# Ordering of the TensorE tower matmuls against ScalarE's reads of the shared PSUM bank YD, in the software-pipelined DLRM/CIN kernel

A Trainium2 kernel in raw Bass, reviewed for correctness before it was run.

## The reference

~~~python
import numpy as np
import jax
import jax.numpy as jnp
def _softmax(x, axis=-1):
    return jax.nn.softmax(x, axis=axis)
def _gelu(x):
    return jax.nn.gelu(x, approximate=True)
def _silu(x):
    return jax.nn.silu(x)
def _sigmoid(x):
    return jax.nn.sigmoid(x)
def _layernorm(x, axis=-1, eps=1e-05):
    m = jnp.mean(x, axis=axis, keepdims=True)
    v = jnp.var(x, axis=axis, keepdims=True)
    return (x - m) / jnp.sqrt(v + eps)
def _scatter_add(tgt, idx, src, axis=0):
    return tgt.at[idx].add(src)
def _segment_sum(src, seg, n):
    return jax.ops.segment_sum(src, seg, n)
kernel_name = 'mk_dlrm_tower_d1_rec_r8_147a77'
def setup_inputs(seed: int=0):
    np.random.seed(seed)
    _w = jnp.asarray
    def _rec_inputs():
        import jax
        import jax.numpy as jnp
        _tk = jax.random.key(seed)
        dense_ctx = jax.random.normal(jax.random.fold_in(_tk, 190), (512, 16), jnp.float32)
        ids = jnp.stack([jax.random.randint(jax.random.fold_in(_tk, 200 + f), (512,), 0, v, jnp.int32) for f, v in enumerate([1250, 1250, 12500, 1000, 12500, 1250, 12500, 1000, 1250, 1250, 1250, 12500, 12500, 1250, 12500, 12500])], axis=1)
        tbl_0 = 0.05 * jax.random.normal(jax.random.fold_in(_tk, 500 + 0), (1250, 256), jnp.float32)
        tbl_1 = 0.05 * jax.random.normal(jax.random.fold_in(_tk, 500 + 1), (1250, 256), jnp.float32)
        tbl_2 = 0.05 * jax.random.normal(jax.random.fold_in(_tk, 500 + 2), (12500, 256), jnp.float32)
        tbl_3 = 0.05 * jax.random.normal(jax.random.fold_in(_tk, 500 + 3), (1000, 256), jnp.float32)
        tbl_4 = 0.05 * jax.random.normal(jax.random.fold_in(_tk, 500 + 4), (12500, 256), jnp.float32)
        tbl_5 = 0.05 * jax.random.normal(jax.random.fold_in(_tk, 500 + 5), (1250, 256), jnp.float32)
        tbl_6 = 0.05 * jax.random.normal(jax.random.fold_in(_tk, 500 + 6), (12500, 256), jnp.float32)
        tbl_7 = 0.05 * jax.random.normal(jax.random.fold_in(_tk, 500 + 7), (1000, 256), jnp.float32)
        tbl_8 = 0.05 * jax.random.normal(jax.random.fold_in(_tk, 500 + 8), (1250, 256), jnp.float32)
        tbl_9 = 0.05 * jax.random.normal(jax.random.fold_in(_tk, 500 + 9), (1250, 256), jnp.float32)
        tbl_10 = 0.05 * jax.random.normal(jax.random.fold_in(_tk, 500 + 10), (1250, 256), jnp.float32)
        tbl_11 = 0.05 * jax.random.normal(jax.random.fold_in(_tk, 500 + 11), (12500, 256), jnp.float32)
        tbl_12 = 0.05 * jax.random.normal(jax.random.fold_in(_tk, 500 + 12), (12500, 256), jnp.float32)
        tbl_13 = 0.05 * jax.random.normal(jax.random.fold_in(_tk, 500 + 13), (1250, 256), jnp.float32)
        tbl_14 = 0.05 * jax.random.normal(jax.random.fold_in(_tk, 500 + 14), (12500, 256), jnp.float32)
        tbl_15 = 0.05 * jax.random.normal(jax.random.fold_in(_tk, 500 + 15), (12500, 256), jnp.float32)
        _rk = jax.random.fold_in(_tk, 7)
        W_top1 = 0.125 * jax.random.normal(jax.random.fold_in(_tk, 801), (64, 512), jnp.float32)
        W_top2 = 0.0441942 * jax.random.normal(jax.random.fold_in(_tk, 802), (512, 256), jnp.float32)
        W_top3 = 0.0625 * jax.random.normal(jax.random.fold_in(_tk, 803), (256, 1), jnp.float32)
        b_top1 = jnp.zeros((512,), jnp.float32)
        b_top2 = jnp.zeros((256,), jnp.float32)
        return (dense_ctx, ids, tbl_0, tbl_1, tbl_2, tbl_3, tbl_4, tbl_5, tbl_6, tbl_7, tbl_8, tbl_9, tbl_10, tbl_11, tbl_12, tbl_13, tbl_14, tbl_15, W_top1, b_top1, W_top2, b_top2, W_top3)
    dense_ctx, ids, tbl_0, tbl_1, tbl_2, tbl_3, tbl_4, tbl_5, tbl_6, tbl_7, tbl_8, tbl_9, tbl_10, tbl_11, tbl_12, tbl_13, tbl_14, tbl_15, W_top1, b_top1, W_top2, b_top2, W_top3 = _rec_inputs()
    def _L0_rec_setup():
        import jax, jax.numpy as jnp
        import numpy as np
        B, F, E = (512, 16, 256)
        N_LAYERS = 3
        key = jax.random.key(seed)
        k1, k2, k3 = jax.random.split(key, 3)
        x = jax.random.normal(k1, (B, F, E), dtype=jnp.float32)
        Ws = jax.random.normal(k2, (N_LAYERS, F, F * F), dtype=jnp.float32) * 0.05
        bs = jax.random.normal(k3, (N_LAYERS, F), dtype=jnp.float32) * 0.05
        return {'x': x, 'Ws': Ws, 'bs': bs}
    _L0_rec_all = _L0_rec_setup()
    _L0_rec_in = {k: v for k, v in _L0_rec_all.items() if k in ('Ws', 'bs')}
    del _L0_rec_all
    return {'dense_ctx': dense_ctx, 'ids': ids, 'tbl_0': tbl_0, 'tbl_1': tbl_1, 'tbl_2': tbl_2, 'tbl_3': tbl_3, 'tbl_4': tbl_4, 'tbl_5': tbl_5, 'tbl_6': tbl_6, 'tbl_7': tbl_7, 'tbl_8': tbl_8, 'tbl_9': tbl_9, 'tbl_10': tbl_10, 'tbl_11': tbl_11, 'tbl_12': tbl_12, 'tbl_13': tbl_13, 'tbl_14': tbl_14, 'tbl_15': tbl_15, 'W_top1': W_top1, 'b_top1': b_top1, 'W_top2': W_top2, 'b_top2': b_top2, 'W_top3': W_top3, 'L0_rec_Ws': _L0_rec_in['Ws'], 'L0_rec_bs': _L0_rec_in['bs']}
def reference(dense_ctx, ids, tbl_0, tbl_1, tbl_2, tbl_3, tbl_4, tbl_5, tbl_6, tbl_7, tbl_8, tbl_9, tbl_10, tbl_11, tbl_12, tbl_13, tbl_14, tbl_15, W_top1, b_top1, W_top2, b_top2, W_top3, L0_rec_Ws, L0_rec_bs):
    import jax
    import jax.numpy as jnp
    def _L0_rec_ref(x, Ws, bs):
        import jax, jax.numpy as jnp
        import numpy as np
        B, F, E = (512, 16, 256)
        N_LAYERS = 3
        B_, F_, E_ = x.shape
        n_layers = Ws.shape[0]
        xk = x
        outs = []
        for i in range(n_layers):
            z = jnp.einsum('bfe,bge->bfge', x, xk).reshape(B_, F_ * F_, E_)
            z = jnp.swapaxes(z, 1, 2)
            z = jnp.einsum('bcl,oc->bol', z, Ws[i]) + bs[i][None, :, None]
            z = jax.nn.relu(z)
            z = jnp.sum(z, axis=-1)
            outs.append(z)
            xk = jnp.broadcast_to(z[:, :, None], (B_, F_, E_))
        return jnp.concatenate(outs, axis=1)
    e = jnp.stack([tbl_0[ids[:, 0]], tbl_1[ids[:, 1]], tbl_2[ids[:, 2]], tbl_3[ids[:, 3]], tbl_4[ids[:, 4]], tbl_5[ids[:, 5]], tbl_6[ids[:, 6]], tbl_7[ids[:, 7]], tbl_8[ids[:, 8]], tbl_9[ids[:, 9]], tbl_10[ids[:, 10]], tbl_11[ids[:, 11]], tbl_12[ids[:, 12]], tbl_13[ids[:, 13]], tbl_14[ids[:, 14]], tbl_15[ids[:, 15]]], axis=1)
    z = _L0_rec_ref(e, L0_rec_Ws, L0_rec_bs)
    z = z.reshape(z.shape[0], -1)
    h = jnp.concatenate([z, dense_ctx], axis=1)
    h = jnp.maximum(h @ W_top1 + b_top1, 0.0)
    h = jnp.maximum(h @ W_top2 + b_top2, 0.0)
    y = h @ W_top3
    return y
_drawn_inputs = setup_inputs
def setup_inputs(seed=0):
    import zlib
    import numpy as np
    out = dict(_drawn_inputs(seed))
    spreads = {'b_top1': (0.0, 2.0), 'b_top2': (0.0, 2.0)}
    factors = {'dense_ctx': 8.0}
    for name, (base, spread) in spreads.items():
        noise = np.random.default_rng([zlib.crc32(name.encode()), seed]).standard_normal(out[name].shape)
        drawn = base * np.exp(spread * noise) if base else spread * noise
        out[name] = jnp.asarray(drawn.astype(out[name].dtype))
    for name, factor in factors.items():
        out[name] = (out[name] * factor).astype(out[name].dtype)
    return out
~~~

## The kernel before

This version failed with a data race:

~~~text
PsumBankConflict: PSUM bank conflict (core 0): PE WRITE(YD) and the earlier Activation READ(YD) both use PSUM bank 6, partitions 0-31, and nothing orders them: the earlier instruction is Activation instruction #101 and engine PE is only synchronized with Activation instructions through #100. Two engines may not access one 2048-byte PSUM bank within the same 32-partition quadrant at the same time, reads included and whether or not their bytes overlap (here partitions 0-127 on Activation and 0-127 on PE): the bank is one single-ported RAM per partition and the hardware does not arbitrate. On trn2 the NEFF runs to completion and NRT reports TRAINIUM_NC_ERROR_TYPE_PSUM_COLLISION (NRT_EXEC_COMPLETED_WITH_ERR, code 1004), a colliding read can return corrupted data and a colliding Activation or DVE write is mostly dropped; measured for every pairing of a PE write, an Activation read or write and a DVE read or write in one block, clean across quadrants and across banks. Order the two with a semaphore wait, or put them on different banks. (neuron-cc's scheduler fences such pairs, in a pass concourse does not run; Tile serializes the accesses to each PSUM bank.)
Prior Instruction I-622 : ACT Activation wait:S[u_ready]>=8 out=[dt.float32@U_set+896:[[2432, 128], [192, 2], [1, 64]]] in=[dt.float32@YD_set:[[512, 128], [1, 128]], 0, 1, 0] func=ActivationFunctionType.Copy  update:S[u_read]++1
[cut]
~~~

~~~python
from contextlib import ExitStack
import numpy as np
import concourse.bass as bass
from concourse import mybir
F32 = mybir.dt.float32
I32 = mybir.dt.int32
ACT = mybir.ActivationFunctionType
AX = mybir.AxisListType
ALU = mybir.AluOpType
B, F, E = 512, 16, 256
P = 128
GB = P // F
NT = 4
UB = NT * GB
NU = B // UB
NV = 2
NPR = 3
EH = 64
NC = E // EH
NQ = 2
HB = UB // NQ
HC = P
CB = 2
SB = NQ * CB
NJ = 4
TR = P // NJ
PAIRS = F * (F - 1) // 2
COLS = PAIRS + F
YC = CB * COLS
NS = NU + 1
H1, H2 = 512, 256
HC1, HC2 = H1 // P, H2 // P
ROWS = 96
KROWS = ROWS + F + 1
VOCAB = [1250, 1250, 12500, 1000, 12500, 1250, 12500, 1000, 1250, 1250, 1250, 12500, 12500, 1250,
         12500, 12500]
FIRST_PAIR = {8: 0, 4: 64, 2: 96, 1: 112}
ROOT_HALF = float(np.sqrt(np.float32(0.5)))
POOL_FIRST = 2
POOL_ROWS = {8: 5, 9: 5, 10: 5, 11: 5, 12: 5, 13: 5, NU - 1: 8}
STAGES = [(s, l) for s in range(NU + 1) for l in range(2) if 0 <= s - l < NU]
ACT_SHARE = {(NU - 2, 0): 2, (NU - 1, 1): 2, (NU, 1): 2, (NU - 3, 1): 0, (NU - 2, 1): 0}
FOLDS = [(NU - 3, 1), (NU - 2, 1)]
DVE_SUMS = [(NU - 2, 0), (NU - 1, 1), (NU, 1)]
ACT_SUMS = STAGES[:STAGES.index((NU - 4, 0))] + [
    (NU - 4, 0), (NU - 3, 0), (NU - 2, 0), (NU - 4, 1), (NU - 1, 0), (NU - 1, 1), (NU, 1)]
PIECES = [(NU - 2, 0), (NU - 2, 1), (NU - 1, 0), (NU - 1, 1), (NU, None)]
PIECE_BLOCKS = [(0, SB), (SB, 2 * SB), (0, CB), (CB, 2 * SB), (SB, 2 * SB)]
PC = 4
NK = NU // PC
PW = PC * UB
LAST = NK - 1
FLOW = 2
FIRST = 7
LOOP = range(3, FIRST)
TOWER_LOOP = range(FIRST, NU - 1)
def pool_rows(n):
    return POOL_ROWS.get(n, 4) if n >= POOL_FIRST else 0
def act_share(half):
    return ACT_SHARE.get(half, SB)
def build(nc, table, ids, vocab, ident, mask_g, spread, sel, w0, w1l, w2l, b0row, bias,
          w1, w2, b2, w3, b2row, w3row, dense, out):
    ctx = ExitStack()
    with ctx:
        def sb(name, shape, dt=F32):
            return ctx.enter_context(nc.sbuf_tensor(name, shape, dt))
        def pb(name, shape):
            return ctx.enter_context(nc.psum_tensor(name, shape, F32))
        def sem(name):
            return ctx.enter_context(nc.semaphore(name))
        ids_sb = sb("ids_sb", [P, B // GB], I32)
        vocab_sb = sb("vocab_sb", [P, 3])
        idf = sb("idf", [P, B // GB])
        idw = sb("idw", [P, B // GB])
        idx = sb("idx", [P, B // GB], I32)
        X = sb("X", [P, NV, NT, E])
        XT = sb("XT", [P, NV, NQ, NC, HC])
        PR = sb("PR", [P, 2, NQ, NC, GB, COLS])
        U = sb("U", [P, (NS + 2) * 2 * SB * F])
        zz = sb("zz", [P, NS + 1, 2 * SB])
        z2 = sb("z2", [P, NU, SB])
        zx = sb("zx", [P, 2 * SB, F])
        prod = sb("prod", [P, NPR, 2 * SB, F, F])
        ident_sb = sb("ident_sb", [P, P])
        mask_g_sb = sb("mask_g_sb", [P, F])
        spread_sb = sb("spread_sb", [P, P])
        sel_sb = sb("sel_sb", [P, P // F, TR])
        w0_sb = sb("w0_sb", [P, NC, TR])
        w1l_sb = sb("w1l_sb", [P, NC, TR])
        w2l_sb = sb("w2l_sb", [P, NC, TR])
        b0row_sb = sb("b0row_sb", [1, TR])
        minus_half = sb("minus_half", [1, CB * F])
        bias_sb = sb("bias_sb", [P, 3])
        floor_sb = sb("floor_sb", [P, 3])
        lifted_sb = sb("lifted_sb", [P, 3])
        bias2 = sb("bias2", [P, 1])
        w1_sb = sb("w1_sb", [KROWS, H1])
        w2_sb = sb("w2_sb", [P, HC1, H2])
        b2_sb = sb("b2_sb", [P, HC2])
        w3_sb = sb("w3_sb", [P, HC2])
        H = sb("H", [KROWS, B])
        h1 = sb("h1", [P, 2, HC1, PW])
        h2 = sb("h2", [P, HC2, PW])
        b2row_sb = sb("b2row_sb", [1, H2])
        ones = sb("ones", [1, PW])
        w3row_sb = sb("w3row_sb", [P, H2])
        weighted = sb("weighted", [P, H2])
        y_last = sb("y_last", [PW, 1])
        y_sb = sb("y_sb", [1, B])
        T = pb("T", [P, 2, NQ, NC, HC])
        Y = pb("Y", [P, 2, 512])
        YD = pb("YD", [P, 512])
        ZB = pb("ZB", [P, 512])
        zb = ZB[:, 0:2 * SB * F].rearrange("q (b g) -> q b g", g=F)
        mask_g_ps = ZB[:, P:P + F]
        ids_in = sem("ids_in")
        vocab_in = sem("vocab_in")
        ident_in = sem("ident_in")
        bias_in = sem("bias_in")
        spread_in = sem("spread_in")
        consts_in = sem("consts_in")
        weights_in = sem("weights_in")
        dense_in = sem("dense_in")
        index_ready = sem("index_ready")
        dve_step = sem("dve_step")
        bias2_ready = sem("bias2_ready")
        floors_ready = sem("floors_ready")
        minus_half_ready = sem("minus_half_ready")
        gathered = [[sem(f"gathered{v}{q}") for q in range(NQ)] for v in range(NV)]
        transposed = sem("transposed")
        xt_ready = sem("xt_ready")
        squared = sem("squared")
        dve_products = sem("dve_products")
        pool_products = sem("pool_products")
        u_ready = sem("u_ready")
        u_read = sem("u_read")
        y_ready = sem("y_ready")
        z0_ready = sem("z0_ready")
        mask_ready = sem("mask_ready")
        zx_ready = sem("zx_ready")
        zb_ready = sem("zb_ready")
        prod_ready = sem("prod_ready")
        act_summed = sem("act_summed")
        dve_summed = sem("dve_summed")
        pool_step = sem("pool_step")
        relu_ready = sem("relu_ready")
        folded = sem("folded")
        fold_summed = sem("fold_summed")
        zeroed = sem("zeroed")
        h_in = sem("h_in")
        selected = sem("selected")
        hidden1 = sem("hidden1")
        hidden2 = sem("hidden2")
        output = sem("output")
        h_ready = sem("h_ready")
        h1_ready = sem("h1_ready")
        h1_dve = sem("h1_dve")
        last_done = sem("last_done")
        h2_ready = sem("h2_ready")
        y_done = sem("y_done")
        stored = sem("stored")
        def wait(eng, s, value):
            if not isinstance(value, int) or value > 0:
                eng.wait_ge(s, value)
        def halves_filled(n):
            return NQ * (n + 1)
        def dve_done(n, h=NQ - 1):
            if isinstance(n, int) and n <= 0:
                return 1 + h if n == 0 else 0
            return NU + 1 + h if isinstance(n, int) and n == NU - 1 else n + 2
        def pool_done(n, h=NQ - 1):
            return n + 1 - POOL_FIRST + (h if isinstance(n, int) and n == NU - 1 else 0)
        def stage_blocks(s):
            return (SB if s == NU else 0), (SB if s == 0 else 2 * SB)
        def outer_done(half, part=0):
            return STAGES.index(half) + 1 + (STAGES.index(half) > STAGES.index((NU - 1, 0))) + part
        def piece(s, part=None):
            return NU - 1 + PIECES.index((s, part)) if isinstance(s, int) and s >= NU - 2 else s + 1
        def piece_blocks(s, part=None):
            return PIECE_BLOCKS[PIECES.index((s, part))] if s >= NU - 2 else stage_blocks(s)
        def wait_sums(eng, half):
            if half in ACT_SUMS:
                eng.wait_ge(act_summed, ACT_SUMS.index(half) + 1)
            if half in DVE_SUMS:
                eng.wait_ge(dve_summed, DVE_SUMS.index(half) + 1)
            if half in FOLDS:
                eng.wait_ge(fold_summed, FOLDS.index(half) + 1)
        def sum_to(half):
            s, l = half
            return zz[:, s + 1, SB:2 * SB] if l == 0 else z2[:, s - 1, :]
        def sums_of(k):
            n0, n1 = PC * k, PC * (k + 1)
            return zz[:, n0:n1, 0:SB], zz[:, n0 + 1:n1 + 1, SB:2 * SB], z2[:, n0:n1, :]
        def stage_u(s):
            return U[:, s * P:(s + 1) * P].rearrange("q (b f) -> q b f", f=F)
        T_bank = [[T[:, p, q, :, :].rearrange("q c n -> q (c n)") for q in range(NQ)]
                  for p in range(2)]
        def zb_of(s, part=None):
            if isinstance(s, int) and s >= NU - 2 and part != 1:
                return T_bank[0][0][:, 0:P].rearrange("q (b g) -> q b g", g=F)
            return zb
        def u_psum(n, l):
            if isinstance(n, int) and n == NU - 1:
                return T_bank[0][1][:, 0:SB * F] if l else YD[:, 4 * P - SB * F:4 * P]
            return YD[:, SB * F * l:SB * F * (l + 1)]
        def hidden1_psum(k, half):
            bank = (YD[:, P:], YD[:, P:]) if k < FLOW else (YD[:, P:], T_bank[1][1]) if k < LAST else \
                (Y[:, 1, :], YD[:, P:])
            return bank[half][:, 0:2 * PW].rearrange("q (c n) -> q c n", n=PW)
        def hidden2_psum(k, c):
            return YD[:, P + PW * c:P + PW * (c + 1)] if k < FLOW else T_bank[1][0][:, PW * c:PW * (c + 1)]
        def output_psum(k):
            return YD[0:1, 3 * P:4 * P] if k < FLOW else T_bank[0][1][0:1, 2 * P:3 * P]
        selected_psum = Y[2 * TR:3 * TR, 0, 0:PW]
        last_psum = T_bank[1][1][:, 2 * PW:2 * PW + H2]
        def h1_of(k, c):
            return h1[:, 1 if k == LAST else 0, c, :]
        def columns(k):
            return slice(PW * k, PW * (k + 1)) if isinstance(k, int) else bass.ds(PW * k, PW)
        block = ctx.enter_context(nc.Block())
        @block.sync
        def _(sp):
            sp.dma_start(ids_sb[:], ids).then_inc(ids_in, 16)
            sp.dma_start(ident_sb[:], ident).then_inc(ident_in, 16)
            sp.dma_start(bias_sb[:], bias).then_inc(bias_in, 16)
            for tile, src in ((w1l_sb, w1l), (w2l_sb, w2l), (w0_sb, w0), (mask_g_sb, mask_g),
                              (b0row_sb, b0row)):
                sp.dma_start(tile[:], src).then_inc(consts_in, 16)
            sp.wait_ge(xt_ready, 1)
            sp.dma_start(spread_sb[:], spread).then_inc(spread_in, 16)
            sp.wait_ge(xt_ready, 2 * NQ)
            for tile, src in ((sel_sb, sel), (w1_sb, w1), (w2_sb, w2), (b2_sb, b2), (w3_sb, w3),
                              (b2row_sb, b2row), (w3row_sb, w3row)):
                sp.dma_start(tile[:], src).then_inc(weights_in, 16)
            sp.dma_start(H[ROWS:KROWS, :], dense).then_inc(dense_in, 16)
            sp.wait_ge(zeroed, 1)
            def to_rows(k, l):
                src = sums_of(k)[l]
                for g in range(P // F):
                    sp.dma_start(H[TR * l:TR * l + F, PW * k + SB * PC * g:PW * k + SB * PC * (g + 1)]
                                 .rearrange("q (n b) -> q n b", b=SB), src[F * g:F * (g + 1), :, :])\
                        .then_inc(h_in, 16)
            for k in range(LAST):
                wait_sums(sp, (PC * (k + 1), 1))
                sp.wait_ge(z0_ready, 2 * PC * (k + 1))
                for l in range(3):
                    to_rows(k, l)
            sp.wait_ge(z0_ready, 2 * NU)
            to_rows(LAST, 0)
            wait_sums(sp, (NU - 1, 0))
            to_rows(LAST, 1)
            sp.wait_ge(y_done, LAST)
            sp.dma_start(out[:, 0:PW * LAST], y_sb[:, 0:PW * LAST]).then_inc(stored, 16)
            sp.wait_ge(last_done, 1)
            sp.dma_start(out[:, PW * LAST:B].rearrange("x (n y) -> (x n) y", y=1), y_last[:]).then_inc(stored, 16)
            sp.wait_ge(stored, 32)
        def multiply(eng, pr, x0, x1, rect):
            h, f0, f1 = rect
            first = FIRST_PAIR[h]
            pr = pr[:, :, first:first + F // 2 * h].rearrange("q n (k f g) -> q n k f g", f=h, g=h)
            if (f0, f1) == (0, h):
                pr = pr.rearrange("q n k f g -> q n k (f g)")
            else:
                pr = pr[:, :, 0, f0:f1, :]
            x0 = x0.rearrange("q (n f x) -> q n f x", f=2 * h, x=1)[:, :, f0:f1, :]
            x1 = x1.rearrange("q (n x g) -> q n x g", g=2 * h, x=1)[:, :, :, h:2 * h]
            shape = [P, x0.shape[1], f1 - f0, h]
            return eng.tensor_tensor(pr, x0.broadcast_to(shape), x1.broadcast_to(shape), ALU.mult)
        def views(n, qs):
            if len(qs) == NQ:
                return (PR[:, n % 2, :, :, :, :].rearrange("q h c b s -> q (h c b) s"),
                        T[:, n % 2, :, :, :].rearrange("q h c n -> q (h c n)"),
                        XT[:, n % NV, :, :, :].rearrange("q h c n -> q (h c n)"))
            h = qs[0]
            return (PR[:, n % 2, h, :, :, :].rearrange("q c b s -> q (c b) s"),
                    T[:, n % 2, h, :, :].rearrange("q c n -> q (c n)"),
                    XT[:, n % NV, h, :, :].rearrange("q c n -> q (c n)"))
        @block.gpsimd
        def _(pool):
            def gather(n):
                wait(pool, transposed, halves_filled(n - NV))
                for g in range(NT):
                    pool.indirect_dma_start(
                        out=X[:, n % NV, g, :], out_offset=None, in_=table,
                        in_offset=bass.IndirectOffsetOnAxis(
                            ap=idx[:, NT * n + g:NT * n + g + 1], axis=0),
                    ).then_inc(gathered[n % NV][g // 2], 16)
            pool.wait_ge(index_ready, 1)
            gather(0)
            pool.wait_ge(index_ready, 2)
            for n in range(1, POOL_FIRST + 2):
                gather(n)
            for n in range(POOL_FIRST, NU):
                wait(pool, y_ready, 2 * (n - 1))
                for qs in ([[0], [1]] if n == NU - 1 else [[0, 1]]):
                    pool.wait_ge(xt_ready, NQ * n + qs[-1] + 1)
                    pr, _, x = views(n, qs)
                    multiply(nc.gpsimd, pr, x, x, (8, 0, pool_rows(n))).then_inc(pool_products, 1)
                if n < NU - 2:
                    gather(n + 2)
            pool.wait_ge(bias_in, 16)
            step = 0
            for s, l in FOLDS:
                b0 = act_share((s, l))
                q = prod[:, s % NPR, SB * l + b0:SB * (l + 1), :, :].rearrange("q b f g -> q b (f g)")
                if (s, l) == FOLDS[0]:
                    pool.wait_ge(prod_ready, outer_done((s, l)))
                    pool.tensor_scalar(q, q, bias_sb[:, l + 1:l + 2], 0.0, ALU.add, ALU.max)\
                        .then_inc(pool_step, 1)
                    step += 1
                    pool.wait_ge(pool_step, step)
                else:
                    pool.wait_ge(relu_ready, FOLDS.index((s, l)))
                pool.tensor_tensor(q[:, :, 0:P], q[:, :, 0:P], q[:, :, P:2 * P], ALU.add)\
                    .then_inc(pool_step, 1)
                step += 1
                pool.wait_ge(pool_step, step)
                pool.tensor_tensor(q[:, :, 0:P // 2], q[:, :, 0:P // 2], q[:, :, P // 2:P], ALU.add)\
                    .then_inc(folded, 1)
        @block.scalar
        def _(act):
            def fill(n, qs=(0, 1)):
                act.wait_ge(transposed, NQ * n + qs[-1] + 1)
                wait(act, dve_products, dve_done(n - NV))
                wait(act, pool_products, pool_done(n - NV))
                wait(act, u_ready, n - NV + 1)
                _, t, x = views(n, qs)
                act.activation(x, t, ACT.Copy).then_inc(xt_ready, len(qs))
            def square(n):
                wait(act, y_ready, 2 * (n - 1))
                act.wait_ge(xt_ready, halves_filled(n))
                pr, _, x = views(n, (0, 1))
                act.activation(pr[:, :, PAIRS:COLS], x.rearrange("q (n f) -> q n f", f=F), ACT.Square,
                               scale=ROOT_HALF).then_inc(squared, 1)
            def read_u(n, ls=(0, 1)):
                at = n * P
                if n == NU - 1:
                    l = ls[0]
                    act.wait_ge(u_ready, NU + l)
                    at += 3 * SB * F * l
                    act.activation(U[:, at:at + SB * F], u_psum(n, l), ACT.Copy).then_inc(u_read, 1)
                    return
                act.wait_ge(u_ready, n + 1 + (n == NU - 2))
                act.activation(U[:, at:at + 3 * P].rearrange("q (k w) -> q k w", k=2)[:, :, 0:SB * F],
                               YD[:, 0:P].rearrange("q (k w) -> q k w", k=2), ACT.Copy)\
                    .then_inc(u_read, 1)
            def sum_y(n, h):
                act.wait_ge(y_ready, 2 * n + h + 1)
                for b in range(CB):
                    y = Y[:, h, b * COLS:(b + 1) * COLS]
                    k = CB * h + b
                    last = act.activation(y, y, ACT.Relu, bias=bias2[:], scale=2.0,
                                          accum_out=zz[:, n, k:k + 1])
                last.then_inc(z0_ready, 1)
            def sum_prod(half, part=None):
                s, l = half
                mine = range(act_share(half))
                act.wait_ge(prod_ready, outer_done(half))
                for b in part or mine:
                    if half == (NU - 1, 0) and b == CB:
                        act.wait_ge(prod_ready, outer_done(half, 1))
                    q = prod[:, s % NPR, SB * l + b, :, :]
                    last = act.activation(q, q, ACT.Relu, bias=bias_sb[:, l + 1:l + 2],
                                          accum_out=sum_to(half)[:, b:b + 1])
                if b == mine[-1]:
                    last.then_inc(act_summed, 1)
            def relu_prod(half):
                s, l = half
                act.wait_ge(prod_ready, outer_done(half))
                q = prod[:, s % NPR, SB * l + act_share(half):SB * (l + 1), :, :]
                act.activation(q, q, ACT.Relu, bias=bias_sb[:, l + 1:l + 2]).then_inc(relu_ready, 1)
            def read_hidden1(k, half):
                act.wait_ge(hidden1, 2 * k + half + 1)
                act.activation(h1[:, 1 if k == LAST else 0, 2 * half:2 * half + 2, :], hidden1_psum(k, half),
                               ACT.Relu).then_inc(h1_ready, 1)
            def read_hidden2(k, c):
                act.wait_ge(hidden2, 2 * k + c + 1)
                act.activation(h2[:, c, :], hidden2_psum(k, c), ACT.Relu, bias=b2_sb[:, c:c + 1])\
                    .then_inc(h2_ready, 1)
            def read_output(k):
                act.wait_ge(output, k + 1)
                act.activation(y_sb[:, columns(k)], output_psum(k), ACT.Copy).then_inc(y_done, 1)
            def read_between(n):
                k, part = (n - FIRST) // PC, (n - FIRST) % PC
                if 0 <= k < FLOW and part >= 1:
                    (read_hidden1(k, 1) if part == 1 else read_hidden2(k, part - 2))
            def read_behind(n):
                k, part = (n - FIRST) // PC, (n - FIRST) % PC
                if 0 <= k < FLOW and part in (0, 3):
                    act.wait_ge(u_ready, n + 1)
                    (read_hidden1(k, 0) if part == 0 else read_output(k))
            act.dma_start(vocab_sb[:], vocab).then_inc(vocab_in, 16)
            fill(0, (0,))
            fill(0, (1,))
            act.wait_ge(bias_in, 16)
            act.wait_ge(bias2_ready, 1)
            for n in range(NU - 1):
                if n >= 1:
                    read_behind(n - 1)
                    read_u(n - 1)
                if n == FIRST:
                    act.wait_ge(weights_in, 16 * 7)
                if n >= 1:
                    sum_y(n - 1, 0)
                if n >= 2:
                    fill(n + 1)
                read_between(n)
                square(n)
                if n == 0:
                    fill(1, (0,))
                    fill(1, (1,))
                if n >= 1:
                    sum_y(n - 1, 1)
                if n == 1:
                    fill(2)
                for half in STAGES:
                    if half[0] == n - 2 and half != (NU - 4, 1):
                        sum_prod(half)
            sum_prod((NU - 4, 1), [0])
            square(NU - 1)
            read_behind(NU - 2)
            read_u(NU - 2)
            read_u(NU - 1, (0,))
            sum_y(NU - 2, 0)
            sum_prod((NU - 4, 1), [1])
            sum_prod((NU - 3, 0), [0])
            sum_y(NU - 2, 1)
            sum_prod((NU - 3, 0), [1, 2, 3])
            sum_prod((NU - 4, 1), [2])
            sum_y(NU - 1, 0)
            sum_prod((NU - 2, 0))
            sum_prod((NU - 4, 1), [3])
            sum_y(NU - 1, 1)
            read_u(NU - 1, (1,))
            relu_prod((NU - 2, 1))
            sum_prod((NU - 1, 0))
            read_hidden1(LAST - 1, 0)
            read_hidden1(LAST - 1, 1)
            sum_prod((NU - 1, 1))
            sum_prod((NU, 1))
            act.wait_ge(selected, 1)
            act.activation(H[2 * TR:3 * TR, columns(LAST)], selected_psum, ACT.Copy).then_inc(h_ready, 1)
            read_hidden2(LAST - 1, 0)
            for c in range(2):
                act.wait_ge(hidden1, 2 * LAST + 1)
                act.activation(h1_of(LAST, c), hidden1_psum(LAST, 0)[:, c, :], ACT.Relu).then_inc(h1_ready, 1)
            read_hidden2(LAST - 1, 1)
            read_output(LAST - 1)
        @block.vector
        def _(dve):
            chain = [0]
            def link(ins):
                chain[0] += 1
                ins.then_inc(dve_step, 1)
                dve.wait_ge(dve_step, chain[0])
            dve.wait_ge(ids_in, 16)
            dve.wait_ge(vocab_in, 16)
            for cols in (slice(0, NT), slice(NT, B // GB)):
                link(dve.tensor_scalar(idw[:, cols], ids_sb[:, cols], 0.0, vocab_sb[:, 0:1], ALU.is_lt,
                                       ALU.mult))
                link(dve.scalar_tensor_tensor(out=idf[:, cols], in0=idw[:, cols],
                                              scalar=vocab_sb[:, 1:2], in1=ids_sb[:, cols],
                                              op0=ALU.add, op1=ALU.add))
                dve.tensor_scalar(idx[:, cols], idf[:, cols], vocab_sb[:, 1:2], vocab_sb[:, 2:3],
                                  ALU.max, ALU.min).then_inc(index_ready, 1)
            dve.memset(minus_half[:], -0.5).then_inc(minus_half_ready, 1)
            dve.memset(ones[:], 1.0).then_inc(minus_half_ready, 1)
            dve.memset(H[0:ROWS, :], 0.0).then_inc(zeroed, 1)
            link(dve.memset(zz[:, 0, SB:2 * SB], 0.0))
            dve.wait_ge(bias_in, 16)
            dve.tensor_scalar(bias2[:], bias_sb[:, 0:1], 2.0, None, ALU.mult)\
                .then_inc(bias2_ready, 1)
            dve.tensor_scalar(floor_sb[:], bias_sb[:], -1.0, None, ALU.mult).then_inc(floors_ready, 1)
            dve.tensor_scalar(lifted_sb[:], bias_sb[:], float(F * F), None, ALU.mult)\
                .then_inc(floors_ready, 1)
            dve.wait_ge(floors_ready, 2)
            def spread_z(s, part=None):
                b0, b1 = piece_blocks(s, part)
                if s < NU and b0 < SB:
                    dve.wait_ge(z0_ready, 2 * s + (1 if b1 == CB else 2))
                if s >= 1 and b1 > SB:
                    wait_sums(dve, (s - 1, 0))
                wait(dve, zb_ready, s if part is None and s < NU else
                     max(piece(*p) for p, (c0, c1) in zip([(NU - 3, None)] + PIECES, [(0, 2 * SB)] + PIECE_BLOCKS)
                         if c0 < b1 and b0 < c1 and piece(*p) < piece(s, part)))
                nb = b1 - b0
                dve.tensor_tensor(
                    zx[:, b0:b1, :],
                    zz[:, s, b0:b1].rearrange("q (b x) -> q b x", x=1).broadcast_to([P, nb, F]),
                    (mask_g_sb[:] if (s, part) == (NU - 1, 0) else mask_g_ps).rearrange("q (x g) -> q x g", x=1).broadcast_to([P, nb, F]),
                    ALU.mult).then_inc(zx_ready, 1)
            def outer(s, ls, part=None):
                for half in STAGES:
                    if half[0] == s - NPR:
                        wait_sums(dve, half)
                dve.wait_ge(zb_ready, piece(s, part))
                dve.wait_ge(u_read, min(s + 1, NU + (s == NU)))
                b0, b1 = SB * ls[0], SB * (ls[-1] + 1)
                if s == NU - 1 and ls == [0]:
                    b0, b1 = CB * part, CB * (part + 1)
                nb = b1 - b0
                dve.tensor_tensor(
                    prod[:, s % NPR, b0:b1, :, :],
                    stage_u(s)[:, b0:b1, :].rearrange("q b (f x) -> q b f x", x=1)
                    .broadcast_to([P, nb, F, F]),
                    zb_of(s, part)[:, b0:b1, :].rearrange("q b (x g) -> q b x g", x=1)
                    .broadcast_to([P, nb, F, F]), ALU.mult).then_inc(prod_ready, len(ls))
            def sum_prod(half):
                s, l = half
                dve.wait_ge(prod_ready, outer_done(half))
                for b in range(act_share(half), SB):
                    q = prod[:, s % NPR, SB * l + b, :, :].rearrange("q f g -> q (f g)")
                    last = dve.tensor_scalar(q, q, floor_sb[:, l + 1:l + 2], lifted_sb[:, l + 1:l + 2],
                                             ALU.max, ALU.add, accum_out=sum_to(half)[:, b:b + 1])
                last.then_inc(dve_summed, 1)
            def sum_fold(half):
                s, l = half
                b0 = act_share(half)
                dve.wait_ge(folded, FOLDS.index(half) + 1)
                q = prod[:, s % NPR, SB * l + b0:SB * (l + 1), :, :].rearrange("q b f g -> q b (f g)")
                dve.tensor_reduce(sum_to(half)[:, b0:SB], q[:, :, 0:P // 2], axis=AX.X, op=ALU.add)\
                    .then_inc(fold_summed, 1)
            def products(n, qs, rect):
                pr, t, x = views(n, qs)
                return multiply(nc.vector, pr, t, x, rect)
            for n in range(NU):
                wait(dve, y_ready, 2 * (n - 1))
                left = [(8, pool_rows(n), 8)] if pool_rows(n) < 8 else []
                if n == 0:
                    for q in range(NQ):
                        dve.wait_ge(xt_ready, q + 1)
                        for rect in [(4, 0, 4)] + left + [(2, 0, 2), (1, 0, 1)]:
                            last = products(n, [q], rect)
                        last.then_inc(dve_products, 1)
                elif n < NU - 1:
                    dve.wait_ge(xt_ready, halves_filled(n))
                    for rect in left:
                        products(n, [0, 1], rect)
                    if n == 2:
                        dve.wait_ge(mask_ready, 1)
                    if n >= 2:
                        spread_z(n - 2)
                    products(n, [0, 1], (4, 0, 4))
                    if n >= 2:
                        outer(n - 2, [0] if n == 2 else [0, 1])
                    products(n, [0, 1], (2, 0, 2))
                    products(n, [0, 1], (1, 0, 1)).then_inc(dve_products, 1)
                else:
                    dve.wait_ge(xt_ready, halves_filled(n))
                    for rect in left + [(4, 0, 4), (2, 0, 2)]:
                        products(n, [0], rect)
                    spread_z(n - 2)
                    products(n, [0], (1, 0, 1)).then_inc(dve_products, 1)
                    for rect in left + [(4, 0, 4)]:
                        products(n, [1], rect)
                    outer(n - 2, [0])
                    outer(n - 2, [1])
                    products(n, [1], (2, 0, 2))
                    spread_z(n - 1, 0)
                    products(n, [1], (1, 0, 1)).then_inc(dve_products, 1)
            outer(NU - 2, [0], 0)
            spread_z(NU - 2, 1)
            spread_z(NU - 1, 0)
            outer(NU - 2, [1], 1)
            sum_prod((NU - 2, 0))
            spread_z(NU - 1, 1)
            outer(NU - 1, [0], 0)
            outer(NU - 1, [0], 1)
            outer(NU - 1, [1], 1)
            sum_fold((NU - 3, 1))
            spread_z(NU)
            sum_prod((NU - 1, 1))
            outer(NU, [1])
            sum_fold((NU - 2, 1))
            sum_prod((NU, 1))
            dve.wait_ge(weights_in, 16 * 7)
            dve.wait_ge(hidden1, 2 * LAST + 2)
            for c in range(2):
                dve.tensor_scalar(h1_of(LAST, 2 + c), hidden1_psum(LAST, 1)[:, c, :], 0.0, None, ALU.max)\
                    .then_inc(h1_dve, 1)
            dve.wait_ge(hidden2, 2 * LAST + 1)
            dve.scalar_tensor_tensor(out=weighted[:], in0=last_psum, scalar=0.0, in1=w3row_sb[:], op0=ALU.max,
                                     op1=ALU.mult, accum_out=y_last[:]).then_inc(last_done, 1)
        @block.tensor
        def _(pe):
            def transpose(n, v, r, hs=(0, 1)):
                wait(pe, xt_ready, halves_filled(n - 2))
                wait(pe, dve_products, dve_done(n - 2))
                for h in hs:
                    pe.wait_ge(gathered[v][h], 32 * r + 32)
                    for c in range(NC):
                        last = pe.transpose(
                            T[:, v, h, c, :],
                            X[:, v, 2 * h:2 * h + 2, :].rearrange("q g (e c) -> q c (g e)", c=NC)
                            [:, c, :], ident_sb[:])
                    last.then_inc(transposed, 1)
            def layer_u(n, v, ls=(0, 1)):
                pe.wait_ge(xt_ready, halves_filled(n))
                if len(ls) == 2:
                    wait(pe, u_read, n)
                for l in ls:
                    for c in range(NC):
                        for j in range(NJ):
                            last = pe.matmul(
                                u_psum(n, l)[TR * j:TR * j + TR, :], (w1l_sb, w2l_sb)[l][:, c, :],
                                XT[:, v, :, c, CB * F * j:CB * F * (j + 1)],
                                start=c == 0, stop=c == NC - 1)
                last.then_inc(u_ready, 1)
            def contract(n, v, h, spreads=()):
                pe.wait_ge(dve_products, dve_done(n, h))
                wait(pe, pool_products, pool_done(n, h))
                pe.wait_ge(squared, n + 1)
                wait(pe, z0_ready, 2 * (n - 1) + h + 1)
                for c in range(NC):
                    if c >= NC - len(spreads):
                        spread_rows(*spreads[c - NC])
                    for j in range(NJ):
                        pe.matmul(
                            Y[TR * j:TR * j + TR, h, 0:YC], w0_sb[:, c, :],
                            PR[:, v, h, c, CB * j:CB * (j + 1), :].rearrange("q b s -> q (b s)"),
                            start=c == 0, stop=False)
                for j in range(NJ):
                    out_d = Y[TR * j:TR * j + TR, h, 0:YC].rearrange("q (b s) -> q b s", b=CB)
                    last = pe.matmul(out_d[:, :, PAIRS:COLS], b0row_sb[:],
                                     minus_half[:].rearrange("q (b f) -> q b f", b=CB),
                                     start=False, stop=True)
                last.then_inc(y_ready, 1)
            def spread_rows(s, part=None):
                b0, b1 = piece_blocks(s, part) if isinstance(s, int) else (0, 2 * SB)
                pe.wait_ge(zx_ready, piece(s, part))
                if not isinstance(s, int):
                    pe.wait_ge(prod_ready, 2 * s - 1)
                elif s == NU:
                    pe.wait_ge(prod_ready, outer_done((NU - 1, 0), 0))
                elif s == NU - 1:
                    pe.wait_ge(prod_ready, outer_done((s - 1, part)))
                elif s >= 1 and part != 0:
                    pe.wait_ge(prod_ready, outer_done((s - 1, min(s - 1, 1))))
                pe.matmul(zb_of(s, part)[:, b0:b1, :], spread_sb[:], zx[:, b0:b1, :], start=True, stop=True)\
                    .then_inc(zb_ready, 1)
            def select(to, src):
                to = to.rearrange("q (g n b) -> q g n b", n=PC, b=SB)
                for g in range(P // F):
                    last = pe.matmul(to[:, g, :, :], sel_sb[:, g, :], src, start=True, stop=True)
                last.then_inc(selected, 1)
            def first_hidden(k, half):
                w = k if isinstance(k, int) else 0
                for c in range(2):
                    at = (2 * half + c) * P
                    last = pe.matmul(hidden1_psum(w, half)[:, c, :], w1_sb[:, at:at + P], H[:, columns(k)],
                                     start=True, stop=True)
                last.then_inc(hidden1, 1)
            def second_hidden(k, c):
                w = k if isinstance(k, int) else 0
                for q in range(HC1):
                    last = pe.matmul(hidden2_psum(w, c), w2_sb[:, q, c * P:(c + 1) * P], h1_of(w, q),
                                     start=q == 0, stop=q == HC1 - 1)
                last.then_inc(hidden2, 1)
            def outputs(k):
                w = k if isinstance(k, int) else 0
                for q in range(HC2):
                    last = pe.matmul(output_psum(w), w3_sb[:, q:q + 1], h2[:, q, :], start=q == 0,
                                     stop=q == HC2 - 1)
                last.then_inc(output, 1)
            def keep_busy(to, count):
                for _ in range(count):
                    pe.matmul(to, ident_sb[:], ident_sb[:], start=True, stop=True)
            pe.wait_ge(ident_in, 16)
            keep_busy(ZB[:, 2 * P:3 * P], 10)
            def step(n, v, r, k=None, part=None):
                contract(n - 1, 1 - v, 0)
                if isinstance(n, int) and n == 2:
                    pe.wait_ge(spread_in, 16)
                spread_rows(n - 2)
                transpose(n + 1, 1 - v, r + v)
                if part == 1:
                    pe.wait_ge(h1_ready, 2 * k + 1)
                    first_hidden(k, 1)
                elif part in (2, 3):
                    pe.wait_ge(h1_ready, 2 * k + 2)
                    if part == 3:
                        pe.wait_ge(h2_ready, 2 * k + 1)
                    second_hidden(k, part - 2)
                contract(n - 1, 1 - v, 1)
                if part == 0:
                    pe.wait_ge(weights_in, 16 * 7)
                    pe.wait_ge(dense_in, 16)
                    pe.wait_ge(h_in, 16 * 24 * (k + 1))
                    pe.wait_ge(u_read, n)
                    first_hidden(k, 0)
                elif part == 1:
                    pe.wait_ge(h1_ready, 2 * k + 2)
                elif part == 2:
                    pe.wait_ge(h2_ready, 2 * k + 1)
                elif part == 3:
                    pe.wait_ge(h2_ready, 2 * k + 2)
                    outputs(k)
                layer_u(n, v)
            transpose(0, 0, 0)
            keep_busy(ZB[:, 2 * P:3 * P], 8)
            pe.wait_ge(consts_in, 16 * 5)
            pe.wait_ge(minus_half_ready, 1)
            pe.matmul(mask_g_ps, ident_sb[:], mask_g_sb[:], start=True, stop=True).then_inc(mask_ready, 1)
            transpose(1, 1, 0, (0,))
            keep_busy(ZB[:, 2 * P:3 * P], 4)
            contract(0, 0, 0)
            transpose(1, 1, 0, (1,))
            layer_u(0, 0)
            contract(0, 0, 1)
            transpose(2, 0, 1)
            layer_u(1, 1)
            for n in range(2, LOOP[0]):
                step(n, n % NV, n // NV)
            with nc.tensor.Fori(1, len(LOOP) // NV + 1) as i:
                step(NV * i + 1, 1, i)
                step(NV * i + 2, 0, i + 1)
            with nc.tensor.Fori(0, len(TOWER_LOOP) // PC) as i:
                for part in range(PC):
                    n = FIRST + part
                    step(PC * i + n, n % NV, PC // NV * i + n // NV, i, part)
            last = (NU - 1) % NV
            layer_u(NU - 1, last, (0,))
            contract(NU - 2, 1 - last, 0)
            spread_rows(NU - 3)
            contract(NU - 2, 1 - last, 1)
            contract(NU - 1, last, 0, [(NU - 2, 0)])
            contract(NU - 1, last, 1, [(NU - 2, 1), (NU - 1, 0)])
            layer_u(NU - 1, last, (1,))
            spread_rows(NU - 1, 1)
            pe.wait_ge(h_in, 16 * 24 * LAST)
            pe.wait_ge(y_done, LAST - 1)
            for half in range(2):
                first_hidden(LAST - 1, half)
            spread_rows(NU)
            pe.wait_ge(h1_ready, 2 * LAST)
            second_hidden(LAST - 1, 0)
            second_hidden(LAST - 1, 1)
            pe.wait_ge(minus_half_ready, 2)
            pe.matmul(last_psum, ones[:], b2row_sb[:], start=True, stop=False)
            for half in STAGES:
                if half[1] == 1 and half[0] > PC * LAST:
                    wait_sums(pe, half)
            select(selected_psum, sums_of(LAST)[2])
            pe.wait_ge(h_in, 16 * (24 * LAST + 16))
            pe.wait_ge(h_ready, 1)
            for half in range(2):
                first_hidden(LAST, half)
            for q in range(HC1):
                if q < 2:
                    pe.wait_ge(h1_ready, 2 * LAST + 1 + q)
                else:
                    pe.wait_ge(h1_dve, q - 1)
                tile = pe.matmul(last_psum, h1_of(LAST, q), w2_sb[:, q, :], start=False, stop=q == HC1 - 1)
            tile.then_inc(hidden2, 1)
            pe.wait_ge(h2_ready, 2 * LAST)
            outputs(LAST - 1)
def layout(inputs):
    f32 = np.float32
    a = {k: np.asarray(v) for k, v in inputs.items()}
    p = np.arange(P)
    first = np.concatenate([[0], np.cumsum(VOCAB)[:-1]])
    vocab = np.stack([np.tile(v, GB) for v in (np.array(VOCAB), first, first + np.array(VOCAB) - 1)],
                     axis=1).astype(f32)
    def stationary(l):
        w = np.zeros((2, EH, NC, 2, F), f32)
        for h in range(2):
            w[h, :, :, h, :] = a["L0_rec_Ws"][l].T.reshape(EH, NC, F)
        return w.reshape(P, NC, TR)
    group = p // F
    sel = np.zeros((P, P // F, TR), f32)
    sel[p, group, p % F] = 1
    bs = a["L0_rec_bs"]
    w1 = np.zeros((KROWS, H1), f32)
    for l in range(3):
        w1[TR * l:TR * l + F] = a["W_top1"][F * l:F * l + F]
    w1[ROWS:ROWS + F] = a["W_top1"][3 * F:]
    w1[ROWS + F] = a["b_top1"]
    slot = np.arange(B).reshape(NK, P // F, PC, NQ, CB)
    slot = slot.reshape(NK, NJ, 2, PC, NQ, CB).transpose(0, 3, 4, 2, 1, 5).reshape(B)
    return {
        "table": np.concatenate([a[f"tbl_{f}"] for f in range(F)], axis=0),
        "ids": a["ids"][slot].reshape(B // GB, P).T, "vocab": vocab,
        "ident": np.eye(P, dtype=f32),
        "mask_g": (p[:, None] % F == np.arange(F)).astype(f32),
        "spread": (group[:, None] == group[None, :]).astype(f32),
        "sel": sel,
        "w0": stationary(0), "w1l": stationary(1), "w2l": stationary(2),
        "b0row": np.tile(bs[0], 2)[None, :],
        "bias": np.stack([np.tile(b, P // F) for b in bs], axis=1),
        "w1": w1,
        "w2": a["W_top2"].reshape(H1 // P, P, H2).transpose(1, 0, 2),
        "b2": a["b_top2"].reshape(H2 // P, P).T,
        "w3": a["W_top3"].reshape(H2 // P, P).T,
        "b2row": a["b_top2"][None, :], "w3row": np.tile(a["W_top3"].T, (P, 1)),
        "dense": np.concatenate([a["dense_ctx"].T, np.ones((1, B), f32)]),
    }
def kernel(**inputs):
    import concourse.bacc as bacc
    from concourse.bass_utils import run_bass_kernel_spmd
    nc = bacc.Bacc("TRN2", target_bir_lowering=False, num_devices=1)
    arrays, args = {}, {}
    for name, v in layout(inputs).items():
        v = np.ascontiguousarray(v)
        arrays[f"in_{name}"] = v
        args[name] = nc.dram_tensor(f"in_{name}", v.shape, mybir.dt.from_np(v.dtype),
                                    kind="ExternalInput").ap()
    out = nc.dram_tensor("out_0", (1, B), F32, kind="ExternalOutput").ap()
    build(nc, out=out, **args)
    r = run_bass_kernel_spmd(nc, [arrays], core_ids=[0])
    return r.results[0]["out_0"].reshape(B, 1)
~~~

## The change

The kernel runs two slices of the top MLP inside the CIN loop. Their hidden-layer and output matmuls share PSUM tensor `YD` with the per-step `layer_u` results. The change makes TensorE wait for ScalarE's `read_u` of the previous step before it writes hidden-layer results into `YD` in parts 1 to 3 of each tower group. Part 0 already holds such a wait, so all four parts then follow the same rule.

~~~diff
--- before.py
+++ after.py
@@ -672,8 +672,10 @@
                 if isinstance(n, int) and n == 2:
                     pe.wait_ge(spread_in, 16)
                 spread_rows(n - 2)
                 transpose(n + 1, 1 - v, r + v)
+                if part is not None and part >= 1:
+                    pe.wait_ge(u_read, n)
                 if part == 1:
                     pe.wait_ge(h1_ready, 2 * k + 1)
                     first_hidden(k, 1)
                 elif part in (2, 3):
~~~

## The check

The check is the build for the chip, then a run in the instruction-level simulator with its race detector on. The run must end, and the outputs must be finite and agree with the reference within bounds. The ways it can end:

A. it passes
B. a data race: two accesses to the same memory (SBUF, PSUM or DRAM) that nothing orders, a PSUM bank conflict among them
C. a semaphore race: a wait that different increments can meet, or an increment or clear that is not ordered with a wait and can change what the wait sees
D. deadlock or hang: instructions wait on each other for ever, whether the build finds the cycle, the simulator stops, or the run times out
E. NaN or inf turns up in an output or on the way
F. wrong values: finite, but they differ from the reference by more than the check allows
G. a read of memory that was never written or still holds another tile's data, or an access out of bounds
H. the build refuses the kernel: no space, an operand or instruction that the hardware rules do not allow, or a check of the builder such as low-precision accumulation
I. the chip stops the program with an error

## The review, before the run

**Reported conflict.** With NU = 16 and FIRST = 7, the reported read is `read_u(7)` (offset 896 = 7·128, `u_ready` >= 8). The PE write is `first_hidden(0, 1)` in step 8, which waited only for `h1_ready >= 1`. That count comes from `read_hidden1(0, 0)`, one ScalarE instruction before `read_u(7)`. The new `pe.wait_ge(u_read, n)` needs 8, which `read_u(7)` supplies, so this pair is closed.

**Deadlock from the earlier wait.** `read_u(n-1)` comes at the start of ScalarE's trip n, behind only `read_behind(n-1)`. Everything before it needs no PE work later than step n-1, such as `contract(n-2, ..., 1)`, `spread_rows(n-3)` and `layer_u(n-1)`. It needs nothing from `contract(n-1, ..., 1)`, which now sits behind the wait. `layer_u(n)` already asked for the same value later in the step. Safe.

**YD through steps 7 to 14.**
- Part 0: `first_hidden(k, 0)` follows `u_read >= n`. ScalarE reads it only after `u_ready >= n+1`, when `layer_u(n)` has finished.
- Part 1: the write follows `u_read`, and `layer_u` follows `h1_ready >= 2k+2`.
- Parts 2 and 3: each write follows `u_read`, and `h2_ready` precedes the next write.
- `outputs(0)` in step 10 is read by `read_output(0)` before `read_u(10)`. Step 11's write waits for `u_read >= 11`, which covers that read.

**SBUF and semaphores in the loop.**
- `h1` and `h2` reuse for k = 1 is ordered through `hidden2` and `output`.
- `h_in` reaches 384 and then 768 with no later DMAs in flight. The k = 1 copies need the (8,1) sums and the k = 2 copies need the (12,1) sums, both produced after the matching PE wait.
- Shapes, dtypes and register-valued waits are unchanged in kind.

**Loop exit, the least trusted place.** The last tower step is n = 14 (k = 1, part 3). PE runs `outputs(1)` into `output_psum(1)`, which is `YD[0:1, 384:512]`, then `layer_u(14)`. It then falls straight into `layer_u(NU - 1, last, (0,))`.
- That call writes `u_psum(15, 0)`, which is `YD[:, 448:512]`.
- `if len(ls) == 2:` skips its `u_read` wait, so its only wait is `xt_ready >= 32`. `fill(15)` meets that in ScalarE's trip 14.

ScalarE reads `outputs(1)` in `read_behind(NU - 2)`, after the loop, behind `sum_prod((NU - 4, 1), [0])` and `square(NU - 1)`.
- Its waits are `u_ready >= 15` (`layer_u(14)`) and `output >= 2`. Neither covers `layer_u(15, (0,))`, which raises `u_ready` to 16.
- `read_u(14)` does wait for 16 through `+ (n == NU - 2)`, but it comes after `read_output(1)`.
- On the PE side the latest ScalarE event known is `h2_ready >= 4`, `read_hidden2(1, 1)` in trip 14. `pe.wait_ge(y_done, LAST - 1)` comes far later, before `first_hidden(2, ...)`.

So `read_output(1)` and the matmuls of `layer_u(15, (0,))` use bank 6, partitions 0-31, in no order. The Trainium skill's PSUM page says a PE write and a ScalarE read in one bank and quadrant collide whatever their addresses.

Here the bytes overlap as well: columns 448 to 511 of partition 0. If PE goes first, half of slice 1's outputs are replaced by u values. The new wait lies inside `step` and does not reach this call. `layer_u(15, (0,))` could wait for `y_done >= 2`, or `output_psum` and `u_psum(15, 0)` could be put in different banks.

**Later doubt.** `pe.wait_ge(h_in, 16 * 24 * LAST)` can overlap `to_rows(LAST, 0)`, whose copies increment the same semaphore and need only `z0_ready >= 32`. That comes after the YD pair.

**Numerics.** Unchanged by the edit. No NaN source or unwritten read was found in the changed span.

Chances: A 3%, B 85%, C 4%, D 2%, E 0.5%, F 4%, G 0.5%, H 0.5%, I 0.5%.

Forecast: B

## The result

The version failed with a data race.

~~~text
PsumBankConflict: PSUM bank conflict (core 0): Activation READ(YD) and the earlier PE WRITE(YD) both use PSUM bank 6, partitions 0-31, and nothing orders them: the earlier instruction is PE instruction #1245 and engine Activation is only synchronized with PE instructions through #1232. Two engines may not access one 2048-byte PSUM bank within the same 32-partition quadrant at the same time, reads included and whether or not their bytes overlap (here partitions 0-31 on PE and 0-0 on Activation): the bank is one single-ported RAM per partition and the hardware does not arbitrate. On trn2 the NEFF runs to completion and NRT reports TRAINIUM_NC_ERROR_TYPE_PSUM_COLLISION (NRT_EXEC_COMPLETED_WITH_ERR, code 1004), a colliding read can return corrupted data and a colliding Activation or DVE write is mostly dropped; measured for every pairing of a PE write, an Activation read or write and a DVE read or write in one block, clean across quadrants and across banks. Order the two with a semaphore wait, or put them on different banks. (neuron-cc's scheduler fences such pairs, in a pass concourse does not run; Tile serializes the accesses to each PSUM bank.)
Prior Instruction I-2224 :  PE Matmult out=[dt.float32@YD_set+448:[[512, 32], [1, 64]]] in=[dt.float32@XT_set+1408:[[2048, 128], [512, 2], [1, 32]], dt.float32@w1l_sb_set+96:[[128, 128], [1, 32]]] start_tensor_calc=False stop_tensor_calc=True tile_size=(128, 32) tile_position=(0, 0) 
Current Instruction I-823 : ACT Activation wait:S[output]>=2 out=[dt.float32@y_sb_set+128:[[512, 1], [1, 128]]] in=[dt.float32@YD_set+384:[[512, 1], [1, 128]], 0, 1, 0] func=ActivationFunctionType.Copy  update:S[y_done]++1
~~~

## The repair

A later version passed the same check. Against the failing version:

~~~diff
--- before.py
+++ after.py
@@ -37,7 +37,7 @@
 FIRST_PAIR = {8: 0, 4: 64, 2: 96, 1: 112}
 ROOT_HALF = float(np.sqrt(np.float32(0.5)))
 POOL_FIRST = 2
-POOL_ROWS = {8: 5, 9: 5, 10: 5, 11: 5, 12: 5, 13: 5, NU - 1: 8}
+POOL_ROWS = {9: 5, 14: 5, NU - 1: 8}
 STAGES = [(s, l) for s in range(NU + 1) for l in range(2) if 0 <= s - l < NU]
 ACT_SHARE = {(NU - 2, 0): 2, (NU - 1, 1): 2, (NU, 1): 2, (NU - 3, 1): 0, (NU - 2, 1): 0}
 FOLDS = [(NU - 3, 1), (NU - 2, 1)]
@@ -148,6 +148,7 @@
         fold_summed = sem("fold_summed")
         zeroed = sem("zeroed")
         h_in = sem("h_in")
+        h_last_in = sem("h_last_in")
         selected = sem("selected")
         hidden1 = sem("hidden1")
         hidden2 = sem("hidden2")
@@ -201,7 +202,7 @@
             return zb
         def u_psum(n, l):
             if isinstance(n, int) and n == NU - 1:
-                return T_bank[0][1][:, 0:SB * F] if l else YD[:, 4 * P - SB * F:4 * P]
+                return T_bank[0][1][:, 0:SB * F] if l else YD[:, 2 * P:2 * P + SB * F]
             return YD[:, SB * F * l:SB * F * (l + 1)]
         def hidden1_psum(k, half):
             bank = (YD[:, P:], YD[:, P:]) if k < FLOW else (YD[:, P:], T_bank[1][1]) if k < LAST else \
@@ -239,7 +240,7 @@
                 for g in range(P // F):
                     sp.dma_start(H[TR * l:TR * l + F, PW * k + SB * PC * g:PW * k + SB * PC * (g + 1)]
                                  .rearrange("q (n b) -> q n b", b=SB), src[F * g:F * (g + 1), :, :])\
-                        .then_inc(h_in, 16)
+                        .then_inc(h_in if k < LAST else h_last_in, 16)
             for k in range(LAST):
                 wait_sums(sp, (PC * (k + 1), 1))
                 sp.wait_ge(z0_ready, 2 * PC * (k + 1))
@@ -387,7 +388,7 @@
             def read_behind(n):
                 k, part = (n - FIRST) // PC, (n - FIRST) % PC
                 if 0 <= k < FLOW and part in (0, 3):
-                    act.wait_ge(u_ready, n + 1)
+                    act.wait_ge(u_ready, n + 1 + (n == NU - 2))
                     (read_hidden1(k, 0) if part == 0 else read_output(k))
             act.dma_start(vocab_sb[:], vocab).then_inc(vocab_in, 16)
             fill(0, (0,))
@@ -731,6 +732,7 @@
             spread_rows(NU - 1, 1)
             pe.wait_ge(h_in, 16 * 24 * LAST)
             pe.wait_ge(y_done, LAST - 1)
+            pe.wait_ge(u_read, NU)
             for half in range(2):
                 first_hidden(LAST - 1, half)
             spread_rows(NU)
@@ -743,7 +745,7 @@
                 if half[1] == 1 and half[0] > PC * LAST:
                     wait_sums(pe, half)
             select(selected_psum, sums_of(LAST)[2])
-            pe.wait_ge(h_in, 16 * (24 * LAST + 16))
+            pe.wait_ge(h_last_in, 16 * 16)
             pe.wait_ge(h_ready, 1)
             for half in range(2):
                 first_hidden(LAST, half)
~~~

## Which parts matter

Each of these was run through the same check:

- the repair without its part at lines 40 to 40 (from `POOL_ROWS = {8: 5, 9: 5, 10: 5, 11: 5, 12: 5, 13: 5, NU - 1: 8}`) of the failing version: passed the check
- only the part of the repair at lines 390 to 390 (from `act.wait_ge(u_ready, n + 1)`) of the failing version: failed with a semaphore race ("SemaphoreRace: PE (I-2356) waits for semaphore $137 h_in >= 1152, which can be met by SP (I-126) (incremented it to 784), SP (I-127) (incremented it to 800), SP (I-128) (incremented it to 816), SP (I-129) (incremented it to 832), SP (I-130) (incremented it to 848), SP (I-131) (incremented it to 864), SP (I-132) (incremented it to 880), SP (I-133) (incremented it to 896), SP (I-134) (incremented it to 912), SP (I-135) (incremented it to 928), SP (I-136) (incremented it to 944), SP (I-137) (incremented it to 960), SP (I-138) (incremented it to 976), SP (I-")
- the repair without its part at lines 204 to 204 (from `return T_bank[0][1][:, 0:SB * F] if l else YD[:, 4 * P - SB * F:4 * P]`) of the failing version: gave wrong values ("output 0 (512, 1): relative error 3.481e-01 (under 2e-2 is asked for); farthest at (196, 0): -0.02302495390176773 for 49.21057891845703")
- the repair without its part at lines 242 to 242 (from `.then_inc(h_in, 16)`) of the failing version: failed with a semaphore race ("SemaphoreRace: PE (I-2357) waits for semaphore $137 h_in >= 1152, which can be met by SP (I-126) (incremented it to 784), SP (I-127) (incremented it to 800), SP (I-128) (incremented it to 816), SP (I-129) (incremented it to 832), SP (I-130) (incremented it to 848), SP (I-131) (incremented it to 864), SP (I-132) (incremented it to 880), SP (I-133) (incremented it to 896), SP (I-134) (incremented it to 912), SP (I-135) (incremented it to 928), SP (I-136) (incremented it to 944), SP (I-137) (incremented it to 960), SP (I-138) (incremented it to 976), SP (I-")
- the repair without its part at lines 734 to 746 (from `for half in range(2):`) of the failing version: deadlocked ("DeadlockException: Deadlock detected! / simulate(): machine quiescent with 12 timeline(s) still parked — deadlock: /   core 0 I-1197: parked on SemWait { wait: SyncWait { sync_type: semaphore, id: 140, ant_name: Some("hidden1"), wait_mode: sem_ge_imm, wait_value: Some(8), wait_reg: None }, receive_overhead_ns: 7 }")
- only the part of the repair at lines 40 to 40 (from `POOL_ROWS = {8: 5, 9: 5, 10: 5, 11: 5, 12: 5, 13: 5, NU - 1: 8}`) of the failing version: failed with a data race, as before

## Why

**The fault.** Two operations use bank 6 (`YD`) in no order.

- PE leaves the tower loop at step n = 14, which is k = 1 and part 3. There `outputs(1)` fills `output_psum(1)`, that is `YD[0:1, 384:512]`. `layer_u(14)` follows and raises `u_ready` to 15.
- The next call is `layer_u(NU - 1, last, (0,))`. It writes `u_psum(15, 0)`, that is `YD[:, 448:512]`. `if len(ls) == 2:` skips its `u_read` wait, so it waits only for `xt_ready >= 32`.
- ScalarE reads `outputs(1)` in `read_behind(NU - 2)`, after `act.wait_ge(u_ready, n + 1)` with value 15 and then `output >= 2`. Neither covers the new writes.

The message fits this. The PE write has `XT_set+1408`, which is 1024 (v = 1) plus 384 (c = 3), and `w1l_sb_set+96`, again c = 3. At `tile_position=(0, 0)` this is j = 0. It is therefore the 13th of the call's 16 matmuls. If #1245 is the 13th in an unbroken count, the first is #1233. #1232 is then the end of `layer_u(14)`, which is exactly how far ScalarE is synchronised. The tool calls the PE write the earlier access, so the overwrite came first.

The edit under review adds its wait inside `step` and does not reach this call. The pair it addressed is no longer the one reported.

**What removes it.** Two lines work together.

- `act.wait_ge(u_ready, n + 1 + (n == NU - 2))` asks for 16, so the read comes after `layer_u(15, (0,))`. Run alone, this line ended the bank conflict, and the run stopped at another fault. It does not cure the values, because it fixes the order as overwrite first, read second.
- The new `u_psum` columns, `YD[:, 2 * P:2 * P + SB * F]` (256 to 319), keep clear of 384 to 511. Without them the repair gave wrong values, worst at (196, 0). Columns 448 to 511 of `YD` hold outputs 192 to 255, and 196 lies among them.

Moving the columns alone would leave both accesses in one bank, and the message says overlap does not matter. That was not run.

**A second fault.** `h_in >= 1152` (16·24·3) could also be met by the last slice's copies, which SP may start while slice 2's are in flight. `h_last_in` separates them: `to_rows(LAST, 0)` and `to_rows(LAST, 1)` give 16·16 = 256. Without the SP half, the semaphore race appears. Without the PE part, the run deadlocks. By the code, PE then waits for `h_in >= 1408`, which stops at 1152, so `hidden1` never reaches 8.

**Not settled.** `pe.wait_ge(u_read, NU)` sits in that same PE part, so no run isolates it. The new columns do overlap `hidden1_psum(2, 0)`, `YD[:, 128:384]`. However, `contract(15, ..., 0)` already waits for `z0_ready >= 29`, which ScalarE raises after `read_u(15, (0,))`. By reading, the wait looks redundant (not run).

`POOL_ROWS` has nothing to do with the fault: the repair passes without it.

## On a chip

Yes, it could do harm on a chip, unless ScalarE's read happened to finish before the PE writes began. The Trainium skill's PSUM page says a PE write and a ScalarE read in one bank and quadrant at once raise a collision and that the read mostly returns wrong data. The code shows a second harm that needs no simultaneity: if the PE writes finish first, they replace 64 of slice 1's 128 outputs.

## The review in hindsight

The review named the fault and the pair that the tool reported. The deciding step was to leave the edited `step` function and follow PE past the loop: "It then falls straight into `layer_u(NU - 1, last, (0,))`." It then compared that call's only wait, `xt_ready >= 32`, with ScalarE's waits for 15 and `output >= 2`.

It also worked out that the bytes overlap, columns 448 to 511. The wrong-value run later confirmed this with its worst error at output 196. Its later doubt about `h_in` was a real second fault, which surfaced as a semaphore race once the bank conflict was gone, and it correctly placed it after the `YD` pair.

Its two remedies, a PE wait for `y_done >= 2` or separate banks, were not run. The repair took a third way: it lets PE write first and separates the columns.

## What to carry to other kernels

When a wait is added inside a loop body to fix a PSUM bank conflict, trace the same bank through the code that follows the loop, because peeled calls may skip the wait. Then check bytes as well as order: a wait that puts the overwrite before the read quiets the race detector and still loses the data. Where one semaphore counts several batches of DMAs, check that a later batch cannot meet an earlier batch's wait.
